# A change to a kernel

A Trainium2 kernel in raw Bass. Each change is traced through the code before it is run; then its result is given, and at the end why.

## The inputs

From the reference program:

~~~python
kernel_name = 'mk_xattn_seq_d2_seqx_r4_de43a6'
~~~

The reference program's inputs, by name, type and shape:

~~~text
x: float32 [16, 128, 256]
ctx_768: float32 [16, 128, 192]
L0_xattn_ln1_w: float32 [256]
L0_xattn_ln1_b: float32 [256]
L0_xattn_ln2_w: float32 [192]
L0_xattn_ln2_b: float32 [192]
L0_xattn_ln3_w: float32 [256]
L0_xattn_ln3_b: float32 [256]
L0_xattn_Wq: float32 [256, 256]
L0_xattn_Wkv: float32 [192, 512]
L0_xattn_Wproj: float32 [256, 256]
L0_xattn_bproj: float32 [256]
L0_xattn_W1: float32 [256, 1024]
L0_xattn_b1: float32 [1024]
L0_xattn_W2: float32 [1024, 256]
L0_xattn_b2: float32 [256]
L1_xattn_norm_w: float32 [256]
L1_xattn_wq: float32 [256, 256]
L1_xattn_wkv: float32 [192, 512]
L1_xattn_wout: float32 [256, 256]
~~~

## The kernel

This version passes the check below. Parts that the changes do not touch are left out, as marked.

~~~python
import concourse.bass as bass
from concourse import mybir
from contextlib import ExitStack
fp32 = mybir.dt.float32
fp32r = mybir.dt.float32r
ALU = mybir.AluOpType
ACT = mybir.ActivationFunctionType
AX = mybir.AxisListType
NB, TOK, C1, C2, H = 16, 128, 256, 192, 16
HD = C1 // H
HID = 4 * C1
KT = C1 // 128
C2B = C2 - 128
NG = 4
GH = H // NG
MH = 128 // HD
VW = HD + 1
HM = HID // 128
NP = NB // 2
EPS = 1e-5
# ... lines 21 to 26 stand in the diff
QUARTERS = 4
def known(n):
    return isinstance(n, int)
def ok(tile):
    return not known(tile) or 0 <= tile < NB
def wait(eng, sem, count):
    if not known(count) or count > 0:
        eng.wait_ge(sem, count)
def upto(tile):
    return min(tile, NB) if known(tile) else tile
def at(step, *numbers):
    for s in numbers:
# ... lines 39 to 44 left out
    at(step, *range(behind, stop))
def build(nc, x, ctx, ln1_w, ln1_b, ln2_w, ln2_b, ln3_w, ln3_b, Wq, Wkv, Wproj, bproj, W1, b1, W2, b2,
          norm_w, wq, wkv, wout, rope, halves, picks, out):
    es = ExitStack()
    with es:
        def sb(name, *shape, dtype=fp32):
            return es.enter_context(nc.sbuf_tensor(name, list(shape), dtype))
        def ps(name):
            return es.enter_context(nc.psum_tensor(name, [128, 512], fp32))
        def sem(name):
            return es.enter_context(nc.semaphore(name))
        ident = sb("ident", 128, 128)
# ... lines 57 to 63 stand in the diff
        qkT_r = sb("qkT_r", 128, RING, 2, 4, TOK, dtype=fp32r)
        masked = sb("masked", 128, RING, 2, 4, 2, TOK, dtype=fp32r)
        pair = masked[:, :, :, 0:KT, :, :]
        vals = sb("vals", 128, 2, H, VW)
        rot_a, rot_b, rot_sq, qk_unit = (sb(n, 128, 512) for n in ("rot_a", "rot_b", "rot_sq", "qk_unit"))
        PT = sb("PT", 128, NG, 512)
        oT = sb("oT", 128, 512)
        on = sb("on", 128, C1)
        onT = sb("onT", 128, KT, TOK)
        row_sums_inv = sb("row_sums_inv", 128, H)
        row_max = sb("row_max", 128, H)
        max_cols = sb("max_cols", 128, 2, QUARTERS, 32)
        maxT = sb("maxT", 128, TOK, dtype=fp32r)
        picks_t = sb("picks_t", 128, GH)
        picks_wide = sb("picks_wide", 128, GH, TOK, dtype=fp32r)
        ln1_rows = sb("ln1_rows", 128, 2, C1)
        ln2_rows = sb("ln2_rows", 128, 2, C2)
        stats = sb("stats", 128, 2, 12)
        wait_carrier = sb("wait_carrier", 128, 1)
        mean_var = sb("mean_var", 128, 2, 4)
# ... lines 84 to 86 left out
        Wkv_s = sb("Wkv_s", 128, 2, 2 * C1)
        wq_s = sb("wq_s", 128, KT, C1)
        wkv_s = sb("wkv_s", 128, 2, 2 * C1)
        Wproj_s = sb("Wproj_s", 128, KT, C1)
        W1_s = sb("W1_s", 128, KT, HID)
        W2_s = sb("W2_s", 128, HM, C1)
        y_out = Wq_s
        wout_s = sb("wout_s", 128, KT, C1)
        wq_r = sb("wq_r", 128, 2, KT, C1, dtype=fp32r)
        wkv_r = sb("wkv_r", 128, 2, 2, 2 * C1, dtype=fp32r)
        wout_r = sb("wout_r", 128, 2, KT, C1, dtype=fp32r)
        inT_r = sb("inT_r", 128, 2, 2, 4, TOK, dtype=fp32r)
        onT_r = sb("onT_r", 128, 2, KT, TOK, dtype=fp32r)
# ... lines 100 to 102 left out
        bproj_row = sb("bproj_row", 128, C1)
        b2_row = sb("b2_row", 128, C1)
        halves_t = sb("halves_t", 128, 2)
        rope_t = sb("rope_t", 128, 2, HD)
        W1_hi, W1_lo = (sb(n, 128, KT, HID, dtype=fp32r) for n in ("W1_hi", "W1_lo"))
        W2_hi, W2_lo = (sb(n, 128, HM, C1, dtype=fp32r) for n in ("W2_hi", "W2_lo"))
        lnT_hi, lnT_lo = (sb(n, 128, KT, 2 * TOK, dtype=fp32r) for n in ("lnT_hi", "lnT_lo"))
        hT_hi, hT_lo = (sb(n, 128, HM, 2 * TOK, dtype=fp32r) for n in ("hT_hi", "hT_lo"))
        hT = W1_s[:, :, :].rearrange("p k (m n) -> p (k m) n", n=2 * TOK)
        mean_sq = sb("mean_sq", 128, 2, 1)
        mean_sq_eps = sb("mean_sq_eps", 128, 2, 1)
        rms_inv = sb("rms_inv", 128, 2, 1)
        x_sq = W2_s[:, HM - 1, :]
        rot = W2_s[:, 0:4, :].rearrange("p (j k) n -> p j (k n)", j=2)
        norm_sq, norm_sq_min, norm_inv = (sb(n, 128, 2, 2 * H) for n in ("norm_sq", "norm_sq_min", "norm_inv"))
        banks_s = es.enter_context(nc.psum_tensor("banks_s", [128, 4, 512], fp32))
        bank_s = [banks_s[:, n, :] for n in range(4)]
        bank_o = ps("bank_o")
# ... lines 121 to 128 stand in the diff
        w1_hi_done, w1_lo_done, w2_hi_done, w2_lo_done = (sem(k) for k in ("w1_hi_done", "w1_lo_done", "w2_hi_done", "w2_lo_done"))
        def att_sems(n):
            names = ("stats_raw", "stats_ready", "var_ready", "rstd_ready", "norm_done", "in_transposed", "inT_ready",
                     "qk_mm", "v_mm", "v_ready", "scores", "exped", "av", "oT_ready", "o_back", "recip", "on_ready", "on_transposed", "onT_ready",
                     "proj_mm", "res_ready", "bias_added")
            return {k: sem(f"{n}_{k}") for k in names}
        A, C = att_sems("a"), att_sems("c")
        a_centred, a_qk_hi, a_qk_lo, a_masked_hi, a_masked_lo = (
            sem(f"a_{k}") for k in ("centred", "qk_hi", "qk_lo", "masked_hi", "masked_lo"))
        a_maxed, a_max_hi, a_max_lo, a_max_turned, a_maxT, a_shifted = (
            sem(f"a_{k}") for k in ("maxed", "max_hi", "max_lo", "max_turned", "maxT", "shifted"))
        c_inT_hi, c_inT_lo, c_onT_lo, wc_hi, wc_lo = (sem(k) for k in ("c_inT_hi", "c_inT_lo", "c_onT_lo", "wc_hi", "wc_lo"))
        c_loaded = [sem(f"c_loaded{j}") for j in range(2)]
        c_stored = [sem(f"c_stored{j}") for j in range(2)]
        c_rope, c_turned, c_rot, c_rot_sq, c_norm_sq, c_norm_min, c_norm_inv, c_unit, c_unit_hi, c_unit_lo = (
            sem(f"c_{k}") for k in ("rope", "turned", "rot", "rot_sq", "norm_sq", "norm_min", "norm_inv", "unit", "unit_hi", "unit_lo"))
        b_stats_raw, b_stats, b_var, b_rstd, b_norm, b_bias, b_T, b_lnT_hi, b_lnT_lo, b_w1, b_gelu, b_hT_hi, b_hT_lo, b_w2, b_x = (
            sem(f"b_{k}") for k in ("stats_raw", "stats", "var", "rstd", "norm", "bias", "T", "lnT_hi", "lnT_lo", "w1", "gelu",
# ... lines 147 to 152 left out
        def each(col, n, width):
            return col.unsqueeze(2).broadcast_to([128, n, width])
        def quad(q):
            return slice(32 * q, 32 * q + 32)
        def by_quad(ap):
            return ap.rearrange("p (q t e) -> p q t e", q=QUARTERS, t=KT)
        def by_tile(ap):
            return ap.rearrange("p (t q e) -> p q t e", q=QUARTERS, t=KT)
        def part(u):
            return slice(2 * u, 2 * u + 2)
        def w1_part(w, u):
            return w[:, u % 2, HID // 2 * (u // 2):HID // 2 * (u // 2 + 1)]
        @block.sync
        def _(sp):
            def load_in(t, j, loaded):
                if loaded is in_loaded:
# ... lines 169 to 192 stand in the diff
                    sp.wait_ge(C["in_transposed"], s + 1)
                    load_in(s + 2, j, c_loaded)
                if ok(s - 7):
# ... lines 196 to 204 stand in the diff
            pipeline(sp, step_c, 0, STEPS_C, peeled=8, behind=NB - 2)
            for j in range(2):
                sp.wait_ge(c_stored[j], NP * LOADED)
        @block.gpsimd
        def _(pool):
            nc.gpsimd.memset(ident[:, :], 0.0).then_inc(ident_ready, 1)
            nc.gpsimd.memset(minus_half[:, :], -0.5).then_inc(const_ready, 1)
            nc.gpsimd.memset(eps_t[:, :], EPS).then_inc(const_ready, 1)
            pool.wait_ge(ident_ready, 1)
            nc.gpsimd.affine_select(out=ident[:, :], in_=ident[:, :], compare_op=ALU.not_equal, fill=1.0, base=0,
                                    pattern=[[-1, 128]], channel_multiplier=1).then_inc(ident_ready, 1)
            nc.gpsimd.memset(vals[:, :, :, :], 1.0).then_inc(ones_ready, 1)
            def inverse_std(t):
                if ok(t):
                    j = t % 2
                    pool.wait_ge(A["stats_ready"], 2 * t + 2)
                    nc.gpsimd.tensor_tensor(var_eps[:, j, :], mean_var[:, j, 1:4:2], eps_t[:, :], ALU.add)\
                        .then_inc(A["var_ready"], 1)
                    pool.wait_ge(A["var_ready"], t + 1)
                    nc.gpsimd.tensor_tensor(rstd[:, j, :], var_eps[:, j, :], minus_half[:, 0:2], ALU.pow)\
                        .then_inc(A["rstd_ready"], 1)
            def residual_bias(t):
# ... lines 227 to 233 stand in the diff
                if ok(t):
                    r = t % RING
                    pool.wait_ge(a_qk_lo, t + 1)
                    wait(pool, a_shifted, t - 2)
                    for half in range(2):
                        ones = halves_t[:, half:half + 1].unsqueeze(2).broadcast_to([128, 4, TOK])
                        nc.gpsimd.tensor_tensor(masked[:, r, 1, :, half, :], qkT_r[:, r, 1, :, :].bitcast(fp32), ones, ALU.mult)\
                            .then_inc(a_masked_lo, 1)
            def step_a(s):
                inverse_std(s)
                residual_bias(s)
# ... lines 245 to 253 stand in the diff
                nc.gpsimd.tensor_tensor(var_eps[:, :, 0], mean_var[:, :, 1], eps_t[:, :], ALU.add).then_inc(b_var, 1)
                pool.wait_ge(b_var, p + 1)
                nc.gpsimd.tensor_tensor(rstd[:, :, 0], var_eps[:, :, 0], minus_half[:, 0:2], ALU.pow).then_inc(b_rstd, 1)
                pool.wait_ge(b_norm, 2 * p + 2)
                for j in range(2):
                    nc.gpsimd.tensor_tensor(tile_of(2 * p + j), tile_of(2 * p + j), b2_row[:, :], ALU.add).then_inc(b_bias, 1)
# ... lines 260 to 266 stand in the diff
            pool.wait_ge(w2_hi_done, 4)
            for u in range(4):
                nc.gpsimd.tensor_tensor(W2_lo[:, part(u), :], W2_s[:, part(u), :], W2_hi[:, part(u), :].bitcast(fp32), ALU.subtract)\
                    .then_inc(w2_lo_done, 1)
            with pool.Fori(0, NP - 2) as i:
                norm_b(i + 2)
            def rms(t, j):
                if ok(t):
                    pool.wait_ge(C["stats_ready"], t + 1)
                    nc.gpsimd.tensor_tensor(mean_sq_eps[:, j, :], mean_sq[:, j, :], eps_t[:, 0:1], ALU.add)\
                        .then_inc(C["var_ready"], 1)
                    pool.wait_ge(C["var_ready"], t + 1)
                    nc.gpsimd.tensor_tensor(rms_inv[:, j, :], mean_sq_eps[:, j, :], minus_half[:, 0:1], ALU.pow)\
                        .then_inc(C["rstd_ready"], 1)
            def head_norms(t, j):
                if ok(t):
                    pool.wait_ge(c_norm_min, t + 1)
                    nc.gpsimd.tensor_tensor(norm_inv[:, j, :], norm_sq_min[:, j, :], minus_half[:, :], ALU.pow)\
                        .then_inc(c_norm_inv, 1)
            def step_c(p, j):
                s = 2 * p + j
                rms(s, j)
                head_norms(s - 2, j)
            pipeline(pool, step_c, 0, STEPS_C, peeled=8)
        @block.scalar
        def _(act):
            for n, v in enumerate((ln1_w, ln1_b)):
                act.dma_start(ln1_rows[:, n, :], v.unsqueeze(0).broadcast_to([128, C1])).then_inc(ln_rows_loaded, LOADED)
# ... lines 295 to 300 stand in the diff
                    wait(act, A["v_mm"], t - 1)
                    nc.scalar.activation(inT[:, t % 2, :, :], bank_t[:, :].rearrange("p (a b) -> p a b", a=4), ACT.Copy)\
                        .then_inc(A["inT_ready"], 1)
            def queries_keys_hi(t):
                if ok(t):
                    act.wait_ge(A["qk_mm"], t + 1)
                    wait(act, a_shifted, t - 2)
                    nc.scalar.activation(qkT_r[:, t % RING, 0, :, :], bank_qk[:, :].rearrange("p (a b) -> p a b", a=4), ACT.Copy)\
                        .then_inc(a_qk_hi, 1)
            def masked_hi(t):
                if ok(t):
                    act.wait_ge(a_qk_hi, t + 1)
                    for half in range(2):
                        nc.scalar.activation(masked[:, t % RING, 0, :, half, :], qkT_r[:, t % RING, 0, :, :].bitcast(fp32),
                                             ACT.Copy, scale=halves_t[:, half:half + 1]).then_inc(a_masked_hi, 1)
# ... lines 316 to 320 left out
            def maxima_T(t):
                if ok(t):
                    act.wait_ge(a_max_turned, t + 1)
                    wait(act, a_shifted, t)
                    nc.scalar.activation(maxT[:, :], bank_qk[:, 0:TOK], ACT.Copy).then_inc(a_maxT, 1)
            def exps_a(t):
                if ok(t):
                    act.wait_ge(a_shifted, t + 1)
                    wait(act, A["av"], t)
                    for h in range(2):
                        nc.scalar.activation(PT[:, 2 * h:2 * h + 2, :], banks_s[:, 2 * h:2 * h + 2, :], ACT.Exp, scale=HD ** -0.5)\
# ... lines 332 to 337 left out
            def on_T(t):
                if ok(t):
                    act.wait_ge(A["on_transposed"], t + 1)
                    wait(act, A["proj_mm"], t)
                    nc.scalar.activation(onT[:, :, :], bank_y[:, 0:C1].rearrange("p (a b) -> p a b", a=KT), ACT.Copy)\
# ... lines 343 to 346 left out
                    act.wait_ge(b_w1, 4 * p)
                nc.scalar.activation(lnT_hi[:, :, :], bank_t[:, :].rearrange("p (a b) -> p a b", a=KT), ACT.Copy)\
                    .then_inc(b_lnT_hi, 1)
            def step_a(s):
                exps_a(s - 4)
                queries_keys_hi(s - 1)
                on_T(s - 5)
                masked_hi(s - 1)
                out_T(s - 4)
                values_a(s - 2)
                maxima_T(s - 3)
# ... lines 358 to 364 stand in the diff
            lnT_b(0, False)
            step_a(NB + 1)
            step_a(NB + 2)
            def gelu_b(p, later, parts=range(4)):
                for u in parts:
                    c = 4 * p + u + 1
                    act.wait_ge(b_w1, c)
                    if later and u == 0:
                        act.wait_ge(b_w2, 2 * p)
                    for k in range(2):
                        m = 2 * u + k
# ... lines 376 to 413 left out
            def units_hi(t, j):
                if ok(t):
                    act.wait_ge(c_turned, t + 1)
                    wait(act, C["scores"], NG * (t - 1))
                    for half in range(2):
                        nc.scalar.activation(pair[:, j, 0, :, half, :], bank_o[:, 0:C1].rearrange("p (a b) -> p a b", a=KT),
                                             ACT.Copy, scale=halves_t[:, half:half + 1]).then_inc(c_unit_hi, 1)
                    nc.scalar.activation(qkT_r[:, j, 0, KT:, :], bank_o[:, C1:].rearrange("p (a b) -> p a b", a=KT), ACT.Copy)\
                        .then_inc(c_unit_hi, 1)
            def exps(t):
                if ok(t):
                    act.wait_ge(C["scores"], NG * t + NG)
                    wait(act, C["av"], t)
                    for h in range(2):
                        nc.scalar.activation(PT[:, 2 * h:2 * h + 2, :], banks_s[:, 2 * h:2 * h + 2, :], ACT.Exp, scale=HD ** 0.5)\
                            .then_inc(C["exped"], 1)
            def out_T_c(t):
                if ok(t):
                    act.wait_ge(C["av"], t + 1)
                    wait(act, C["o_back"], t)
                    nc.scalar.activation(oT[:, :], bank_y[:, :], ACT.Copy).then_inc(C["oT_ready"], 1)
# ... lines 435 to 457 left out
            inputs_hi(1, 1)
            squares(0, 0)
            gelu_b(NP - 1, True, [1])
            mean_square(2, 0)
            gelu_b(NP - 1, True, [2])
            values_c(0, 0)
            gelu_b(NP - 1, True, [3])
            inputs_hi(2, 0)
            squares(1, 1)
            pipeline(act, step_c, 3, STEPS_C, peeled=8)
        @block.tensor
# ... lines 469 to 476 stand in the diff
                                  start=k == 0, stop=k == KT - 1)
                last.then_inc(b1_mm, 1)
            def split_mm(out, a, b):
                for k in range(2):
                    for n, (x, y) in enumerate(HI_LO):
                        last = mm(out, a[:, x, k, :], b[:, y, k, :], start=k == n == 0, stop=k == 1 and n == 2)
                return last
            def inputs_a(t):
                if ok(t):
                    j = t % 2
                    pe.wait_ge(A["norm_done"], 2 * t + 2)
# ... lines 488 to 490 left out
                    for k in range(2):
                        last = nc.tensor.transpose(bank_t[:, 256 + 128 * k:384 + 128 * k], yn[:, j, 128 * k:128 * k + 128], ident[:, :])
                    last.then_inc(A["in_transposed"], 1)
            def queries_keys_a(t):
                if ok(t):
# ... lines 496 to 503 left out
                    for m in range(KT):
                        for k in range(2):
                            last = mm(bank_qk[:, 256 + 128 * m:384 + 128 * m], Wkv_s[:, k, 128 * m:128 * m + 128],
                                      inT[:, j, 2 + k, :], start=k == 0, stop=k == 1)
                    last.then_inc(A["qk_mm"], 1)
            def values_a(t):
                if ok(t):
                    wait(pe, A["v_ready"], t)
                    wait(pe, A["on_ready"], t - 2)
                    for k in range(2):
                        last = mm(bank_o[:, 0:C1], inT[:, t % 2, 2 + k, :], Wkv_s[:, k, C1:], start=k == 0, stop=k == 1)
                    last.then_inc(A["v_mm"], 1)
            def score_terms(t, rows, columns, stop):
                r = t % RING
                for tile in range(KT):
                    for n, (a, b) in enumerate(HI_LO):
                        for g in range(QUARTERS):
                            last = mm(bank_s[g][:, 2 * TOK * tile:2 * TOK * (tile + 1)], qkT_r[quad(g), r, a, rows + tile, :],
# ... lines 522 to 531 left out
            def maxima_a(t):
                if ok(t):
                    pe.wait_ge(a_max_lo, t + 1)
                    pe.wait_ge(a_qk_lo, upto(t + 3))
                    nc.tensor.transpose(bank_qk[:, 0:TOK], max_cols[:, t % 2, :, :].rearrange("p g c -> p (g c)"), ident[:, :])\
                        .then_inc(a_max_turned, 1)
            def shifted_a(t):
                if ok(t):
# ... lines 540 to 543 left out
                    for r in range(GH):
                        for g in range(QUARTERS):
                            last = mm(bank_s[g][:, TOK * r:TOK * (r + 1)], picks_wide[quad(g), r, :], maxT[quad(g), :],
                                      start=False, stop=r == GH - 1)
                    last.then_inc(a_shifted, 1)
            def weighted_a(t):
                if ok(t):
# ... lines 551 to 557 left out
                    for h in range(H):
                        g, block = h % MH // 2, 2 * (h // MH) + h % 2
                        row, col = 32 * (h % GH), 128 * (h // GH)
# ... lines 561 to 571 left out
            def normed_a(t):
                if ok(t):
                    pe.wait_ge(A["on_ready"], t + 1)
                    wait(pe, A["res_ready"], t)
                    for k in range(KT):
                        last = nc.tensor.transpose(bank_y[:, 128 * k:128 * k + 128], on[:, 128 * k:128 * k + 128], ident[:, :])
                    last.then_inc(A["on_transposed"], 1)
            def project_a(t):
                if ok(t):
                    pe.wait_ge(A["onT_ready"], t + 1)
                    for k in range(KT):
                        last = mm(bank_y[:, 0:C1], onT[:, k, :], Wproj_s[:, k, :], start=k == 0, stop=k == KT - 1)
                    last.then_inc(A["proj_mm"], 1)
            def values_out(out, j, g):
                for r in range(GH):
                    last = mm(out[32 * r:32 * r + VW, 128 * g:128 * g + 128], vals[:, j, GH * g + r, :],
# ... lines 588 to 596 left out
            def step_a(s):
                queries_keys_a(s - 1)
                normed_a(s - 5)
                values_a(s - 2)
                scores_a(s - 2)
                weighted_a(s - 4)
                project_a(s - 5)
                maxima_a(s - 3)
                inputs_a(s)
                back_a(s - 4)
                shifted_a(s - 3)
            pe.wait_ge(ident_ready, 2)
            inputs_a(0)
            pe.wait_ge(w_att_loaded, 3 * LOADED)
            pe.wait_ge(w_padded, 1)
            step_a(1)
# ... lines 613 to 621 stand in the diff
                step_a(s)
            step_a(NB)
            pe.wait_ge(A["oT_ready"], NB - 3)
            turn_b(0)
            step_a(NB + 1)
            step_a(NB + 2)
            def up_b(p, later, parts=range(4)):
                for u in parts:
                    if u == 0:
                        pe.wait_ge(b_lnT_hi, p + 1)
                        pe.wait_ge(b_lnT_lo, p + 1)
                    if later:
                        pe.wait_ge(b_gelu, 4 * p + u - 3)
                    for m in (2 * u, 2 * u + 1):
# ... lines 636 to 640 left out
            def down_b(p, later, both=(range(0, 3), range(3, 4))):
                for parts in both:
                    for j, bank in enumerate((bank_o, bank_y)):
# ... lines 644 to 676 left out
            def inputs_c(t, j, nth):
                if ok(t):
                    pe.wait_ge(C["norm_done"], t + 1)
                    pe.wait_ge(c_loaded[j], LOADED * (nth + 1))
# ... lines 681 to 683 left out
                    for k in range(2):
                        last = nc.tensor.transpose(bank_t[:, 256 + 128 * k:384 + 128 * k], ctx_in[:, j, 128 * k:128 * k + 128], ident[:, :])
                    last.then_inc(C["in_transposed"], 1)
            def queries_keys(t, j):
                if ok(t):
# ... lines 689 to 692 left out
                    split_mm(bank_qk[:, C1:], inT_r[:, j, :, 2:4, :], wkv_r[:, :, :, 0:C1]).then_inc(C["qk_mm"], 1)
            def values_c(t, j):
                if ok(t):
# ... lines 696 to 698 left out
                    split_mm(bank_t[:, 0:C1], inT_r[:, j, :, 2:4, :], wkv_r[:, :, :, C1:]).then_inc(C["v_mm"], 1)
# ... lines 700 to 707 left out
            def scores(t, j):
                if ok(t):
                    pe.wait_ge(c_unit_lo, t + 1)
                    wait(pe, C["exped"], 2 * t)
                    for half in range(KT):
                        for n, (k, q) in enumerate(HI_LO):
                            for g in range(NG):
                                last = mm(bank_s[g][:, 2 * TOK * half:2 * TOK * (half + 1)], qkT_r[quad(g), j, k, KT + half, :],
# ... lines 716 to 718 left out
            def weighted_c(t, j):
                if ok(t):
# ... lines 721 to 723 left out
                    for g in range(NG):
                        last = values_out(bank_y, j, g)
                    last.then_inc(C["av"], 1)
            def back_c(t):
                if ok(t):
                    pe.wait_ge(C["oT_ready"], t + 1)
                    for g in range(NG):
                        last = nc.tensor.transpose(bank_y[:, 128 * g:128 * g + 128], oT[:, 128 * g:128 * g + 128], ident[:, :])
# ... lines 732 to 764 left out
            pe.wait_ge(c_padded, 1)
# ... lines 766 to 771 left out
            inputs_c(2, 0, 1)
            queries_keys(1, 1)
            down_b(NP - 1, True)
            queries_keys(2, 0)
            pe.wait_ge(b_x, NB)
            pe.wait_ge(b_gelu, 4 * NP)
            units_T(0)
            values_c(1, 1)
            inputs_c(3, 1, 1)
            scores(0, 0)
            pipeline(pe, step_c, 4, STEPS_C, peeled=8)
        @block.vector
# ... lines 784 to 800 stand in the diff
                v.scalar_tensor_tensor(w1_part(W1_lo, u), w1_part(W1_s, u), scale, w1_part(W1_hi, u).bitcast(fp32),
                                       ALU.mult, ALU.subtract).then_inc(w1_lo_done, 1)
            def stats_b(p):
                for j in range(2):
                    v.bn_stats(stats[:, j, 0:6], tile_of(2 * p + j)).then_inc(b_stats_raw, 1)
                dve.wait_ge(b_stats_raw, 2 * p + 2)
                v.tensor_copy(wait_carrier[:, :], stats[:, 0, 0:1])
                for j in range(2):
                    v.bn_aggr(mean_var[:, j, 0:2], stats[:, j, 0:6]).then_inc(b_stats, 1)
            def normalise_b(p, later):
                dve.wait_ge(b_stats, 2 * p + 2)
                dve.wait_ge(b_rstd, p + 1)
                if later:
                    dve.wait_ge(b_T, p)
                for j in range(2):
                    v.tensor_scalar(xn[:, j, :], tile_of(2 * p + j), mean_var[:, j, 0:1], rstd[:, j, 0:1],
                                    ALU.subtract, ALU.mult).then_inc(b_norm, 1)
            def split_lnT(p):
                dve.wait_ge(b_lnT_hi, p + 1)
                v.tensor_tensor(lnT_lo[:, :, :], bank_t[:, :].rearrange("p (a b) -> p a b", a=KT), lnT_hi[:, :, :].bitcast(fp32),
                                ALU.subtract).then_inc(b_lnT_lo, 1)
# ... lines 822 to 830 stand in the diff
                    v.bn_aggr(mean_var[:, j, 2:4], stats[:, j, 6:12]).then_inc(A["stats_ready"], 1)
            def normalise(t):
                if ok(t):
                    j = t % 2
                    dve.wait_ge(A["stats_ready"], 2 * t + 2)
# ... lines 836 to 842 stand in the diff
                    v.scalar_tensor_tensor(xn[:, j, :], xn[:, j, :], rstd[:, j, 0:1], ln1_rows[:, 1, :],
                                           ALU.mult, ALU.add).then_inc(A["norm_done"], 1)
                    dve.wait_ge(a_centred, 2 * t + 2)
                    v.scalar_tensor_tensor(yn[:, j, 0:C2], yn[:, j, 0:C2], rstd[:, j, 1:2], ln2_rows[:, 1, :],
                                           ALU.mult, ALU.add).then_inc(A["norm_done"], 1)
            def queries_keys_lo(t):
                if ok(t):
                    r = t % RING
                    dve.wait_ge(a_qk_hi, t + 1)
                    v.tensor_tensor(qkT_r[:, r, 1, :, :], bank_qk[:, :].rearrange("p (a b) -> p a b", a=4),
                                    qkT_r[:, r, 0, :, :].bitcast(fp32), ALU.subtract).then_inc(a_qk_lo, 1)
            def maxima(t):
                if ok(t):
# ... lines 856 to 858 left out
                    for h in range(2):
                        v.tensor_reduce(row_max[:, 8 * h:8 * h + 8],
                                        banks_s[:, 2 * h:2 * h + 2, :].rearrange("p n (r k) -> p (n r) k", k=TOK),
# ... lines 862 to 865 left out
                    v.tensor_copy(max_cols[:, j, :, 0:GH].bitcast(fp32r), by_quarter).then_inc(a_max_hi, 1)
                    dve.wait_ge(a_max_hi, t + 1)
                    v.tensor_tensor(max_cols[:, j, :, GH:2 * GH], by_quarter, max_cols[:, j, :, 0:GH], ALU.subtract)\
                        .then_inc(a_max_lo, 1)
            def heads_a(t):
                if ok(t):
# ... lines 872 to 876 left out
                    v.tensor_tensor(heads(on[:, :]), o[:, :, 0:HD], each(row_sums_inv[:, :], H, HD), ALU.mult)\
                        .then_inc(A["on_ready"], 1)
            def residual_a(t):
                if ok(t):
                    dve.wait_ge(A["proj_mm"], t + 1)
                    dve.wait_ge(A["bias_added"], t + 1)
                    v.tensor_tensor(tile_of(t), tile_of(t), bank_y[:, 0:C1], ALU.add).then_inc(A["res_ready"], 1)
            def step_a(s, stats=statistics, norm=normalise):
                stats(s)
                heads_a(s - 5)
                residual_a(s - 6)
                norm(s)
                queries_keys_lo(s - 1)
                maxima(s - 2)
# ... lines 891 to 899 stand in the diff
            w1_split(0)
            w1_split(1)
            for s in range(5, NB):
                step_a(s)
            dve.wait_ge(A["in_transposed"], NB)
            dve.wait_ge(A["res_ready"], 4)
            stats_b(0)
            heads_a(NB - 5)
            residual_a(NB - 6)
            queries_keys_lo(NB - 1)
            normalise_b(0, False)
# ... lines 911 to 926 left out
            def res_b(p):
                for j, bank in enumerate((bank_o, bank_y)):
# ... lines 929 to 935 left out
                                    ALU.subtract).then_inc(b_hT_lo, 1)
            dve.wait_ge(A["res_ready"], NB)
            split_hT(0)
            split_lnT(1)
            res_b(0)
            def pair_b(n):
                stats_b(n + 1)
                normalise_b(n + 1, True)
                split_hT(n)
                split_lnT(n + 1)
            def split(hi, lo, w, count):
# ... lines 947 to 952 stand in the diff
                v.tensor_scalar(hi, w, scale, None, ALU.mult).then_inc(wc_hi, 1)
                dve.wait_ge(wc_hi, k + 1)
                for t in range(KT):
                    v.scalar_tensor_tensor(lo[:, :, t, :], w[:, :, t, :], scale, hi[:, :, t, :].bitcast(fp32),
                                           ALU.mult, ALU.subtract).then_inc(wc_lo, 1)
            split(wout_r[:, 0], wout_r[:, 1], wout_s[:, :, :], 3)
            with dve.Fori(0, NP - 3) as i:
                pair_b(i + 1)
                res_b(i + 1)
            for k, r in enumerate((128, C2B)):
                split(by_tile(wkv_r[0:r, 0, k, 0:C1]), by_tile(wkv_r[0:r, 1, k, 0:C1]), by_quad(wkv_s[0:r, k, 0:C1]), 4 + 2 * k)
                split(wkv_r[0:r, 0, k, C1:], wkv_r[0:r, 1, k, C1:], wkv_s[0:r, k, C1:], 5 + 2 * k)
            pair_b(NP - 2)
            def normalise_c(t, j):
                if ok(t):
                    dve.wait_ge(C["rstd_ready"], t + 1)
                    wait(dve, C["in_transposed"], t)
                    v.tensor_scalar(xn[:, j, :], tile_of(t), rms_inv[:, j, 0:1], None, ALU.mult).then_inc(C["norm_done"], 1)
# ... lines 971 to 975 left out
            def turns(t):
                if ok(t):
                    dve.wait_ge(C["qk_mm"], t + 1)
                    cos = rope_t[:, 0, :].unsqueeze(1).broadcast_to([128, 2 * H, HD])
                    sin = rope_t[:, 1, :].rearrange("p (s d) -> p s d", s=2).unsqueeze(1).broadcast_to([128, 2 * H, 2, HD // 2])
# ... lines 981 to 994 left out
            def units(t, j):
                if ok(t):
                    dve.wait_ge(c_norm_inv, t + 1)
                    wait(dve, c_turned, t)
                    v.tensor_tensor(heads(qk_unit[:, :], 2 * H), heads(rot[:, j, :], 2 * H),
                                    each(norm_inv[:, j, :], 2 * H, HD), ALU.mult).then_inc(c_unit, 1)
            def units_lo(t, j):
                if ok(t):
                    dve.wait_ge(c_unit_hi, 3 * t + 3)
                    for half in range(2):
                        v.scalar_tensor_tensor(pair[:, j, 1, :, half, :], bank_o[:, 0:C1].rearrange("p (a b) -> p a b", a=KT),
                                               halves_t[:, half:half + 1], pair[:, j, 0, :, half, :].bitcast(fp32),
# ... lines 1007 to 1009 left out
            def heads_out(t):
                if ok(t):
                    o = bank_y[:, :].rearrange("p (h d) -> p h d", h=H)
# ... lines 1013 to 1016 left out
                    v.tensor_tensor(heads(on[:, :]), o[:, :, 0:HD], each(row_sums_inv[:, :], H, HD), ALU.mult)\
# ... lines 1018 to 1023 left out
            def residual_c(t, j, nth):
                if ok(t):
                    dve.wait_ge(C["proj_mm"], t + 1)
                    wait(dve, c_stored[j], LOADED * nth)
# ... lines 1028 to 1063 left out
def kernel(**inputs):
# ... lines 1065 to 1074 left out
    angles = np.einsum('i,j->ij', np.arange(TOK, dtype=np.float32), inv_freq)
    rope = np.stack([np.cos(np.concatenate([angles, angles], -1)),
                     np.concatenate([-np.sin(angles), np.sin(angles)], -1)], 1).astype(np.float32)
    arrays["in_rope"] = rope
    args.append(nc.dram_tensor("in_rope", rope.shape, fp32, kind="ExternalInput").ap())
    halves = np.repeat(np.tile(np.eye(2, dtype=np.float32), (4, 1)), HD, 0)
    arrays["in_halves"] = halves
    args.append(nc.dram_tensor("in_halves", halves.shape, fp32, kind="ExternalInput").ap())
    rows, heads = np.arange(128) % 32, np.arange(GH)
    picks = -((rows[:, None] == heads) | (rows[:, None] == GH + heads)).astype(np.float32)
    arrays["in_picks"] = picks
    args.append(nc.dram_tensor("in_picks", picks.shape, fp32, kind="ExternalInput").ap())
    out = nc.dram_tensor("out_0", (NB, TOK, C1), fp32, kind="ExternalOutput").ap()
# ... lines 1088 to 1090 left out
~~~

## The check

Each version is built for the chip and then run in the instruction-level simulator with its race detector on. The run must end, and the outputs must be finite and agree with the reference within bounds. A version can fail by a data race, a semaphore race, a deadlock, NaN or inf, wrong values, a read of memory that it has not written, or a refusal by the build. The simulator fills memory that was never written with NaN and refuses most reads of bytes that still belong to an earlier tile.

## Change 1, to the kernel above

~~~diff
--- before.py
+++ after.py
@@ -21,6 +21,7 @@
 EPS_L2 = 1e-12
 STEPS_A = NB + 6
 RING = 3
+AHEAD = 4
 STEPS_C = NB + 7
 LOADED = 16
 HI_LO = ((0, 0), (0, 1), (1, 0))
@@ -57,7 +58,7 @@
         eps_t = sb("eps_t", 128, 2)
         minus_half = sb("minus_half", 128, 2 * H)
         x_all = sb("x_all", 128, NB, C1)
-        ctx_in = sb("ctx_in", 128, 2, 2 * 128)
+        ctx_in = sb("ctx_in", 128, AHEAD, 2 * 128)
         xn = sb("xn", 128, 2, C1)
         yn = sb("yn", 128, 2, 2 * 128)
         inT = sb("inT", 128, 2, 4, TOK)
@@ -121,8 +122,9 @@
         bank_y = ps("bank_y")
         bank_t = ps("bank_t")
         bank_qk = ps("bank_qk")
-        in_loaded = [sem(f"in_loaded{j}") for j in range(2)]
+        in_loaded = [sem(f"in_loaded{j}") for j in range(AHEAD)]
         w_att_loaded, w_out_loaded, w_mlp_loaded, w_b1_loaded = sem("w_att"), sem("w_out"), sem("w_mlp"), sem("w_b1")
+        halves_loaded, w1_loaded, act_warm = sem("halves"), sem("w1"), sem("act_warm")
         const_ready, ident_ready, ones_ready, bank_zeroed = (sem(k) for k in ("const", "ident", "ones", "bank_zeroed"))
         a_padded, w_padded, c_padded = sem("a_padded"), sem("w_padded"), sem("c_padded")
         ln_rows_loaded, picks_ready, b1_mm, w_mlp_ready = sem("ln_rows"), sem("picks_ready"), sem("b1_mm"), sem("w_mlp_ready")
@@ -169,24 +171,30 @@
                     sp.dma_start(tile_of(t), x[bass.ds(t, 1)].rearrange("b p c -> p (b c)")).then_inc(loaded[j], LOADED)
                 sp.dma_start(ctx_in[:, j, 0:C2], ctx[bass.ds(t, 1)].rearrange("b p c -> p (b c)")).then_inc(loaded[j], LOADED)
             load_in(0, 0, in_loaded)
-            sp.dma_start(Wkv_s[:, 0, :], Wkv[0:128, :]).then_inc(w_att_loaded, LOADED)
-            sp.dma_start(Wkv_s[0:C2B, 1, :], Wkv[128:C2, :]).then_inc(w_att_loaded, LOADED)
             load_in(1, 1, in_loaded)
-            sp.dma_start(halves_t[:, :], halves).then_inc(w_b1_loaded, LOADED)
-            sp.dma_start(picks_t[:, :], picks).then_inc(w_b1_loaded, LOADED)
+            sp.dma_start(halves_t[:, :], halves).then_inc(halves_loaded, LOADED)
+            sp.dma_start(picks_t[:, :], picks).then_inc(halves_loaded, LOADED)
+            load_in(2, 2, in_loaded)
             sp.dma_start(bproj_row[:, :], bproj.unsqueeze(0).broadcast_to([128, C1])).then_inc(w_out_loaded, LOADED)
-            sp.dma_start(Wproj_s[:, :, :], Wproj.rearrange("(t p) n -> p t n", p=128)).then_inc(w_out_loaded, LOADED)
-            sp.dma_start(rope_t[:, :, :], rope).then_inc(w_b1_loaded, LOADED)
+            load_in(3, 3, in_loaded)
+            sp.dma_start(W1_s[:, :, :], W1.rearrange("(t p) n -> p t n", p=128)).then_inc(w1_loaded, LOADED)
             for n, w in enumerate((ln3_w, ln3_b, norm_w)):
                 sp.dma_start(ln_cols[:, n, :], w.rearrange("(t p) -> p t", p=128), allow_slow_non_contiguous=True).then_inc(w_b1_loaded, LOADED)
             sp.dma_start(b1_cols[:, :], b1.rearrange("(t p) -> p t", p=128), allow_slow_non_contiguous=True).then_inc(w_b1_loaded, LOADED)
-            sp.dma_start(b2_row[:, :], b2.unsqueeze(0).broadcast_to([128, C1])).then_inc(w_out_loaded, LOADED)
-            sp.dma_start(W1_s[:, :, :], W1.rearrange("(t p) n -> p t n", p=128)).then_inc(w_mlp_loaded, LOADED)
-            sp.dma_start(W2_s[:, :, :], W2.rearrange("(t p) n -> p t n", p=128)).then_inc(w_mlp_loaded, LOADED)
-            sp.dma_start(wout_s[:, :, :], wout.rearrange("(t p) n -> p t n", p=128)).then_inc(w_mlp_loaded, LOADED)
-            sp.dma_start(wq_s[:, :, :], wq.rearrange("(t p) n -> p t n", p=128)).then_inc(w_mlp_loaded, LOADED)
-            sp.dma_start(wkv_s[:, 0, :], wkv[0:128, :]).then_inc(w_mlp_loaded, LOADED)
-            sp.dma_start(wkv_s[0:C2B, 1, :], wkv[128:C2, :]).then_inc(w_mlp_loaded, LOADED)
+            for t in range(AHEAD, NB):
+                sp.wait_ge(A["norm_done"], 2 * (t - AHEAD) + 2)
+                load_in(t, t % AHEAD, in_loaded)
+                if t == AHEAD:
+                    sp.dma_start(Wproj_s[:, :, :], Wproj.rearrange("(t p) n -> p t n", p=128)).then_inc(w_out_loaded, LOADED)
+                    sp.dma_start(b2_row[:, :], b2.unsqueeze(0).broadcast_to([128, C1])).then_inc(w_out_loaded, LOADED)
+                elif t == AHEAD + 2:
+                    sp.dma_start(W2_s[:, :, :], W2.rearrange("(t p) n -> p t n", p=128)).then_inc(w_mlp_loaded, LOADED)
+                    sp.dma_start(rope_t[:, :, :], rope).then_inc(w_b1_loaded, LOADED)
+                elif t == AHEAD + 4:
+                    sp.dma_start(wout_s[:, :, :], wout.rearrange("(t p) n -> p t n", p=128)).then_inc(w_mlp_loaded, LOADED)
+                    sp.dma_start(wq_s[:, :, :], wq.rearrange("(t p) n -> p t n", p=128)).then_inc(w_mlp_loaded, LOADED)
+                    sp.dma_start(wkv_s[:, 0, :], wkv[0:128, :]).then_inc(w_mlp_loaded, LOADED)
+                    sp.dma_start(wkv_s[0:C2B, 1, :], wkv[128:C2, :]).then_inc(w_mlp_loaded, LOADED)
             def step_c(p, j):
                 s = 2 * p + j
                 if ok(s + 2):
@@ -196,9 +204,6 @@
                     sp.wait_ge(C["res_ready"], s - 6)
                     sp.dma_start(out[bass.ds(s - 7, 1)].rearrange("b p c -> p (b c)"), y_out[:, 1 - j, :])\
                         .then_inc(c_stored[1 - j], LOADED)
-            for t in range(2, NB):
-                sp.wait_ge(A["norm_done"], 2 * t - 2)
-                load_in(t, t % 2, in_loaded)
             sp.wait_ge(A["norm_done"], 2 * NB)
             for j in range(2):
                 load_in(j, j, c_loaded)
@@ -227,7 +232,7 @@
                 if ok(t):
                     pool.wait_ge(a_centred, 2 * t + 1)
                     if t == 0:
-                        pool.wait_ge(w_out_loaded, 3 * LOADED)
+                        pool.wait_ge(w_out_loaded, LOADED)
                     nc.gpsimd.tensor_tensor(tile_of(t), tile_of(t), bproj_row[:, :], ALU.add)\
                         .then_inc(A["bias_added"], 1)
             def masked_lo(t):
@@ -245,9 +250,12 @@
                 masked_lo(s - 1)
             pool.wait_ge(const_ready, 2)
             inverse_std(0)
-            pool.wait_ge(w_b1_loaded, 7 * LOADED)
+            inverse_std(1)
+            pool.wait_ge(halves_loaded, 2 * LOADED)
             residual_bias(0)
-            for s in range(1, NB + 1):
+            residual_bias(1)
+            masked_lo(0)
+            for s in range(2, NB + 1):
                 step_a(s)
             def norm_b(p):
                 pool.wait_ge(b_stats, 2 * p + 2)
@@ -260,7 +268,7 @@
             norm_b(0)
             pool.wait_ge(b_bias, 2)
             norm_b(1)
-            pool.wait_ge(w_mlp_loaded, 6 * LOADED)
+            pool.wait_ge(w_mlp_loaded, 5 * LOADED)
             pool.wait_ge(b_bias, 4)
             for u in range(4):
                 nc.gpsimd.tensor_copy(W2_hi[:, part(u), :], W2_s[:, part(u), :]).then_inc(w2_hi_done, 1)
@@ -295,6 +303,10 @@
             for n, v in enumerate((ln2_w, ln2_b)):
                 act.dma_start(ln2_rows[:, n, :], v.unsqueeze(0).broadcast_to([128, C2])).then_inc(ln_rows_loaded, LOADED)
             act.dma_start(Wq_s[:, :, :], Wq.rearrange("(t p) n -> p t n", p=128)).then_inc(w_att_loaded, LOADED)
+            act.dma_start(Wkv_s[:, 0, :], Wkv[0:128, :]).then_inc(w_att_loaded, LOADED)
+            act.dma_start(Wkv_s[0:C2B, 1, :], Wkv[128:C2, :]).then_inc(w_att_loaded, LOADED)
+            act.wait_ge(const_ready, 2)
+            nc.scalar.activation(wait_carrier[:, :], minus_half[:, 0:1], ACT.Exp).then_inc(act_warm, 1)
             def inputs_T(t):
                 if ok(t):
                     act.wait_ge(A["in_transposed"], t + 1)
@@ -358,7 +370,7 @@
                 inputs_T(s)
             act.wait_ge(ones_ready, 1)
             inputs_T(0)
-            act.wait_ge(w_b1_loaded, 7 * LOADED)
+            act.wait_ge(halves_loaded, 2 * LOADED)
             for s in range(1, NB):
                 step_a(s)
             step_a(NB)
@@ -469,8 +481,8 @@
         def _(pe):
             mm = nc.tensor.matmul
             def mlp_bias():
-                pe.wait_ge(w_mlp_loaded, 6 * LOADED)
-                pe.wait_ge(w_b1_loaded, 7 * LOADED)
+                pe.wait_ge(w1_loaded, LOADED)
+                pe.wait_ge(w_b1_loaded, 4 * LOADED)
                 for m in range(HM):
                     for k in range(KT):
                         last = mm(bank_y[:, m:m + 1], W1_s[:, k, 128 * m:128 * m + 128], ln_cols[:, 1, k:k + 1],
@@ -613,9 +625,9 @@
             pe.wait_ge(picks_ready, 1)
             step_a(2)
             step_a(3)
-            step_a(4)
             pe.wait_ge(bank_zeroed, 1)
             mlp_bias()
+            step_a(4)
             pe.wait_ge(w_mlp_ready, 1)
             pe.wait_ge(w_out_loaded, 3 * LOADED)
             for s in range(5, NB):
@@ -784,17 +796,15 @@
         def _(dve):
             v = nc.vector
             v.memset(yn[:, :, C2:], 0.0).then_inc(a_padded, 1)
+            v.memset(max_cols[:, :, :, :], 0.0).then_inc(a_padded, 1)
+            v.memset(Wkv_s[C2B:, 1, :], 0.0).then_inc(w_padded, 1)
+            v.memset(bank_y[:, :], 0.0).then_inc(bank_zeroed, 1)
             v.memset(ctx_in[:, :, C2:], 0.0).then_inc(c_padded, 1)
-            def other_fills():
-                v.memset(Wkv_s[C2B:, 1, :], 0.0).then_inc(w_padded, 1)
-                v.memset(max_cols[:, :, :, :], 0.0).then_inc(a_padded, 1)
-                v.memset(bank_y[:, :], 0.0).then_inc(bank_zeroed, 1)
-                v.memset(wkv_r[C2B:, :, 1, :].bitcast(fp32), 0.0).then_inc(c_padded, 1)
-                dve.wait_ge(w_b1_loaded, 7 * LOADED)
-                v.tensor_copy(picks_wide[:, :, :], each(picks_t[:, :], GH, TOK)).then_inc(picks_ready, 1)
+            v.memset(wkv_r[C2B:, :, 1, :].bitcast(fp32), 0.0).then_inc(c_padded, 1)
             def w1_split(u):
                 if u == 0:
-                    dve.wait_ge(w_mlp_loaded, 6 * LOADED)
+                    dve.wait_ge(w1_loaded, LOADED)
+                    dve.wait_ge(w_b1_loaded, 4 * LOADED)
                 scale = ln_cols[:, 0, u % 2:u % 2 + 1]
                 v.tensor_scalar(w1_part(W1_hi, u), w1_part(W1_s, u), scale, None, ALU.mult).then_inc(w1_hi_done, 1)
                 dve.wait_ge(w1_hi_done, u + 1)
@@ -822,9 +832,9 @@
             def statistics(t):
                 if ok(t):
                     j = t % 2
-                    dve.wait_ge(in_loaded[j], 2 * LOADED * (t // 2 + 1))
+                    dve.wait_ge(in_loaded[t % AHEAD], 2 * LOADED * (t // AHEAD + 1))
                     v.bn_stats(stats[:, j, 0:6], tile_of(t)).then_inc(A["stats_raw"], 1)
-                    v.bn_stats(stats[:, j, 6:12], ctx_in[:, j, 0:C2]).then_inc(A["stats_raw"], 1)
+                    v.bn_stats(stats[:, j, 6:12], ctx_in[:, t % AHEAD, 0:C2]).then_inc(A["stats_raw"], 1)
                     dve.wait_ge(A["stats_raw"], 2 * t + 1)
                     v.bn_aggr(mean_var[:, j, 0:2], stats[:, j, 0:6]).then_inc(A["stats_ready"], 1)
                     dve.wait_ge(A["stats_raw"], 2 * t + 2)
@@ -836,7 +846,7 @@
                     wait(dve, A["in_transposed"], t - 1)
                     v.scalar_tensor_tensor(xn[:, j, :], tile_of(t), mean_var[:, j, 0:1], ln1_rows[:, 0, :],
                                            ALU.subtract, ALU.mult).then_inc(a_centred, 1)
-                    v.scalar_tensor_tensor(yn[:, j, 0:C2], ctx_in[:, j, 0:C2], mean_var[:, j, 2:3], ln2_rows[:, 0, :],
+                    v.scalar_tensor_tensor(yn[:, j, 0:C2], ctx_in[:, t % AHEAD, 0:C2], mean_var[:, j, 2:3], ln2_rows[:, 0, :],
                                            ALU.subtract, ALU.mult).then_inc(a_centred, 1)
                     dve.wait_ge(A["rstd_ready"], t + 1)
                     dve.wait_ge(a_centred, 2 * t + 1)
@@ -891,9 +901,13 @@
             statistics(0)
             dve.wait_ge(ln_rows_loaded, 4 * LOADED)
             normalise(0)
-            other_fills()
+            statistics(1)
+            normalise(1)
+            dve.wait_ge(halves_loaded, 2 * LOADED)
+            v.tensor_copy(picks_wide[:, :, :], each(picks_t[:, :], GH, TOK)).then_inc(picks_ready, 1)
             dve.wait_ge(a_padded, 2)
-            for s in range(1, 5):
+            queries_keys_lo(0)
+            for s in range(2, 5):
                 step_a(s)
             dve.wait_ge(b1_mm, 1)
             v.tensor_tensor(b1_all[:, :], bank_y[:, 0:HM], b1_cols[:, :], ALU.add).then_inc(w_mlp_ready, 1)
@@ -947,6 +961,8 @@
                 v.tensor_copy(hi, w).then_inc(wc_hi, 1)
                 dve.wait_ge(wc_hi, count)
                 v.tensor_tensor(lo, w, hi.bitcast(fp32), ALU.subtract).then_inc(wc_lo, 1)
+            dve.wait_ge(w_mlp_loaded, 5 * LOADED)
+            dve.wait_ge(w_b1_loaded, 5 * LOADED)
             for k in range(KT):
                 scale = ln_cols[:, 2, k:k + 1]
                 hi, lo, w = by_tile(wq_r[:, 0, k, :]), by_tile(wq_r[:, 1, k, :]), by_quad(wq_s[:, k, :])
~~~

### Trace

1. Hunks in order.
 - `AHEAD = 4`; `ctx_in` grows from 2 to 4 slots (2 KiB more per partition); `in_loaded` becomes 4 semaphores.
 - New semaphores `halves_loaded`, `w1_loaded`, `act_warm`.
 - SP: loads of tiles 0 to 3 go up front; `Wproj`, `b2`, `W2`, `rope` and the phase C weights move into the loop over t = 4..15. The old loop goes.
 - Pool: `w_out_loaded` wait 3*LOADED becomes LOADED; prologue for tiles 0 and 1; `w_mlp_loaded` 5.
 - ACT: `Wkv` loads, a warm-up Exp into `wait_carrier`, wait on `halves_loaded`.
 - PE: `mlp_bias` waits `w1_loaded` and 4*LOADED of `w_b1_loaded`, and moves before `step_a(4)`.
 - DVE: fills first, `t % AHEAD` indices, prologue for tiles 0 and 1, waits before the weight split.

2. The `ctx_in` ring. Tile 0 uses slot 0, tile 4 reuses it after `sp.wait_ge(A["norm_done"], 2 * (t - AHEAD) + 2)` = 2. `normalise(0)` reads `ctx_in` in its second `a_centred` op, and the second `norm_done` increment follows `dve.wait_ge(a_centred, 2 * t + 2)`. The slot is therefore released. Tile 9: slot 1, wait 12 (tile 5 done), and statistics waits `in_loaded[1]` >= 2*16*3 = 96, three loads of two DMAs. Tile 15: slot 3, wait 24, count 128. Each wait needs every increment issued so far on its semaphore, because reissue follows the consumer. Phase C reloads slots 0 and 1 after `norm_done` 32. The ring closes.

3. Do the fills still precede their readers? `yn` and `max_cols` raise `a_padded` to 2. `Wkv_s[C2B:]` raises `w_padded`, which PE awaits. The `ctx_in` pad covers columns C2 onward, disjoint from the DMAs' 0:C2. All are legal VectorE writes, the PSUM one in fp32.

4. Can the new prologues deadlock? DVE `normalise(1)` needs `rstd_ready` 2; Pool runs `inverse_std(1)` before any load wait. DVE `queries_keys_lo(0)` needs `a_qk_hi` 1 from ACT `step_a(1)`, which needs `qk_mm` 1 from PE `step_a(1)`; that needs tile 0's inputs and the weights. PE `inputs_a(1)` needs `norm_done` 4, already produced by DVE. Pool `masked_lo(0)` waits `a_qk_lo` 1. Pool `step_a(2)` puts `inverse_std(2)` ahead of `residual_bias(2)`. No cycle in the printed lines.

5. Is the `w_att_loaded` wait still total? Three DMAs, now all from ACT; PE waits 3*LOADED. `halves_loaded`: two DMAs, all waits 2*LOADED. `w1_loaded`: one. `w_mlp_loaded`: W2, wout, wq and two wkv make five, waits 5*LOADED. These waits all take the complete sum.

6. `w_out_loaded` has three increments: `bproj_row` before the loop, then `Wproj_s` and `b2_row` at t == 4. Pool's `residual_bias(0)` now waits `pool.wait_ge(w_out_loaded, LOADED)`. Can the later DMAs contribute to that 16? SP issues them after `norm_done` >= 2 and `load_in(4, 0, in_loaded)`. The first `norm_done` pair comes from DVE `normalise(0)`, which depends on `in_loaded[0]`, `ln_rows_loaded` and `rstd_ready` 1. `inverse_std(0)` stands before the `w_out_loaded` wait on Pool. None of these depends on `bproj_row` landing or on Pool passing its wait.

7. Does queue order on SP save it? The Trainium skill's DMA page says completion is not FIFO per issuing engine. It adds that with two DMAs in flight on one semaphore, a wait for the first one's count can pass through the second one's early engine completions. With `bproj_row` at 12 of 16, four increments of `Wproj_s` meet the wait, and Pool reads `bproj_row` before all of it has landed. The wait can be met by different increments. The former 3*LOADED required all three. This is a semaphore race.

8. `w_b1_loaded` has the same shape. Four column loads are issued first, and `rope_t` is the fifth at t == 6, after `norm_done` >= 6 (tile 2). PE `mlp_bias` waits 4*LOADED after its `step_a(3)`, whose `inputs_a(3)` needs `norm_done` 8. So SP may issue `rope_t` before PE reaches that wait, and nothing makes the four loads complete first. DVE's 4*LOADED in `w1_split(0)` likewise comes after `rope_t` may be in flight, though its earlier `b1_mm` wait follows PE's. This is a second instance.

9. `b2_row`: Pool no longer awaits 3*LOADED before `norm_b(0)`. Is the load ordered? `norm_b(0)` follows `b_norm`, from DVE after `dve.wait_ge(A["res_ready"], 4)`; that depends on `proj_mm`, which PE issues after `pe.wait_ge(w_out_loaded, 3 * LOADED)`. Ordered through DVE and PE.

10. `mlp_bias` before `step_a(4)`: could `step_a(4)` overwrite `bank_y[:, 0:HM]` before DVE adds `b1_cols`? `normed_a(-1)` and `project_a(-1)` do nothing at s = 4. The output banks of `weighted_a(0)` and `back_a(0)` are left out. `project_a(s - 5)` writes `bank_y` straight after `weighted_a(s - 4)`, waiting in print only on `onT_ready`, which suggests `weighted_a` uses another bank. Likewise `values_a` waits for an earlier `on_ready` before writing `bank_o`, which fits heads being read from `bank_o`. No fault is shown.

11. The warm-up Exp reads `minus_half` after `const_ready` 2 and writes `wait_carrier`. The printed DVE writer is in `stats_b`, many ACT-to-DVE waits later, and the skill calls the ScalarE queue strict FIFO. This closes on the printed lines.

12. Weighing. The ring, prologues and transitive `b2_row` ordering hold. The partial wait in step 6 is met first, in tile 0's residual bias, and lacks ordering on every schedule, whether or not the values come out stale. Step 8 comes later. The forecast is a semaphore race on `w_out_loaded`.

Verdict before the run: it fails with a semaphore race (chance of passing: 8 in 100).

### Result

The version failed with a semaphore race.

~~~text
SemaphoreRace: SP (I-71) increments semaphore 105:w_out from 16 to 32 and is not ordered after Pool (I-222)'s wait for it >= 16, which can be met by SP (I-60) (incremented it to 16) and also by this update: on hardware the wait may pass after either.
~~~

## Trying a fix

Steps 6 and 7 found this fault. Semaphore 105 is `w_out_loaded`: SP I-60 is the `bproj_row` load, SP I-71 the `Wproj_s` load, and Pool I-222 the wait in `residual_bias(0)`. `rope_t` on `w_b1_loaded` is step 8's twin; both need complete-sum waits.

~~~diff
--- before.py
+++ after.py
@@ -126,4 +126,5 @@
         w_att_loaded, w_out_loaded, w_mlp_loaded, w_b1_loaded = sem("w_att"), sem("w_out"), sem("w_mlp"), sem("w_b1")
         halves_loaded, w1_loaded, act_warm = sem("halves"), sem("w1"), sem("act_warm")
+        bproj_loaded = sem("bproj")
         const_ready, ident_ready, ones_ready, bank_zeroed = (sem(k) for k in ("const", "ident", "ones", "bank_zeroed"))
         a_padded, w_padded, c_padded = sem("a_padded"), sem("w_padded"), sem("c_padded")
@@ -176,5 +177,5 @@
             sp.dma_start(picks_t[:, :], picks).then_inc(halves_loaded, LOADED)
             load_in(2, 2, in_loaded)
-            sp.dma_start(bproj_row[:, :], bproj.unsqueeze(0).broadcast_to([128, C1])).then_inc(w_out_loaded, LOADED)
+            sp.dma_start(bproj_row[:, :], bproj.unsqueeze(0).broadcast_to([128, C1])).then_inc(bproj_loaded, LOADED)
             load_in(3, 3, in_loaded)
             sp.dma_start(W1_s[:, :, :], W1.rearrange("(t p) n -> p t n", p=128)).then_inc(w1_loaded, LOADED)
@@ -190,5 +191,5 @@
                 elif t == AHEAD + 2:
                     sp.dma_start(W2_s[:, :, :], W2.rearrange("(t p) n -> p t n", p=128)).then_inc(w_mlp_loaded, LOADED)
-                    sp.dma_start(rope_t[:, :, :], rope).then_inc(w_b1_loaded, LOADED)
+                    sp.dma_start(rope_t[:, :, :], rope).then_inc(w_mlp_loaded, LOADED)
                 elif t == AHEAD + 4:
                     sp.dma_start(wout_s[:, :, :], wout.rearrange("(t p) n -> p t n", p=128)).then_inc(w_mlp_loaded, LOADED)
@@ -233,5 +234,5 @@
                     pool.wait_ge(a_centred, 2 * t + 1)
                     if t == 0:
-                        pool.wait_ge(w_out_loaded, LOADED)
+                        pool.wait_ge(bproj_loaded, LOADED)
                     nc.gpsimd.tensor_tensor(tile_of(t), tile_of(t), bproj_row[:, :], ALU.add)\
                         .then_inc(A["bias_added"], 1)
@@ -269,5 +270,5 @@
             pool.wait_ge(b_bias, 2)
             norm_b(1)
-            pool.wait_ge(w_mlp_loaded, 5 * LOADED)
+            pool.wait_ge(w_mlp_loaded, 6 * LOADED)
             pool.wait_ge(b_bias, 4)
             for u in range(4):
@@ -630,5 +631,5 @@
             step_a(4)
             pe.wait_ge(w_mlp_ready, 1)
-            pe.wait_ge(w_out_loaded, 3 * LOADED)
+            pe.wait_ge(w_out_loaded, 2 * LOADED)
             for s in range(5, NB):
                 step_a(s)
@@ -962,6 +963,6 @@
                 dve.wait_ge(wc_hi, count)
                 v.tensor_tensor(lo, w, hi.bitcast(fp32), ALU.subtract).then_inc(wc_lo, 1)
-            dve.wait_ge(w_mlp_loaded, 5 * LOADED)
-            dve.wait_ge(w_b1_loaded, 5 * LOADED)
+            dve.wait_ge(w_mlp_loaded, 6 * LOADED)
+            dve.wait_ge(w_b1_loaded, 4 * LOADED)
             for k in range(KT):
                 scale = ln_cols[:, 2, k:k + 1]
~~~

`bproj_loaded` has one load, `w_out_loaded` two, `w_b1_loaded` four and `w_mlp_loaded` six, and every printed wait on them takes the full sum. `rope_t` stays covered by the DVE wait before the phase C splits. The new risks are one more semaphore and a left-out wait that keeps an old count, which could deadlock. A second fault around the moved `mlp_bias` could also show. The printed lines favour a pass. Chance of passing: 84 in 100.

The patched version passed the check.

The pass bears out separate counts: `bproj_loaded` has one load, and the waits on `w_out_loaded`, `w_b1_loaded` and `w_mlp_loaded` take their full sums. This cures the fault in the simulator; the patched version was not run on a chip. The `rope_t` hunks were not tested alone. "both need complete-sum waits" is too strong: ordering the later load after the wait would also serve. Pool's wait before `W2_hi` now also covers `rope_t`, which that copy does not read.

## Why change 1 failed

The rule behind the message is this. For a wait for at least a count, an increment that the wait did not count is safe when it is ordered after the wait, or after the increments that the wait counted. It races when it is ordered after neither and the wait can also be met by it. Before the change Pool waited for `3 * LOADED`, the whole sum, so no increment was left over.

On a chip. The Trainium skill's DMA page says that with two DMAs in flight on one semaphore, the later one's early engine completions can fill the earlier one's count, and reports stale reads from this on trn2. Pool could then add a `bproj_row` that has only partly landed. No chip run of this kernel is shown.

The trace in hindsight. The forecast was right, and steps 6 and 7 decided it. Step 8's second instance was not run as a failure, but its reading of the code holds. The patched version removes it by moving `rope_t` to `w_mlp_loaded`. Step 10 rested on left-out lines and a guess about banks; the pass settles that doubt, and those of steps 4, 9 and 11, for the simulator only.

To carry over. When a wait takes less than the total of the loads on its semaphore, check that every load it does not count is ordered after the wait or after the increments it counts; otherwise order it so, give the counted loads their own semaphore, or wait for the whole sum.
